# A change to a kernel

A Trainium2 kernel in raw Bass. Each change is traced through the code before it is run; then its result is given, and at the end why.

## The inputs

From the reference program:

~~~python
kernel_name = 'mk_recurrent_d1_jaxref_r2_ae2d22'
~~~

The reference program's inputs, by name, type and shape:

~~~text
L0_attn_x: float32 [4, 1024, 1024]
L0_attn_wq: float32 [1024, 1024]
L0_attn_wk: float32 [256, 1024]
L0_attn_wv: float32 [256, 1024]
L0_attn_wo: float32 [1024, 1024]
L0_ffn_in_gamma: float32 [1024]
L0_ffn_in_beta: float32 [1024]
L0_ffn_agg_w: float32 [1024, 1024]
L0_ffn_agg_b: float32 [1024]
L0_ffn_pn_gamma: float32 [1024]
L0_ffn_pn_beta: float32 [1024]
L0_ffn_d1_w: float32 [1024, 4096]
L0_ffn_d1_b: float32 [4096]
L0_ffn_d2_w: float32 [4096, 1024]
L0_ffn_d2_b: float32 [1024]
L0_ffn_bc_w: float32 [1024, 1024]
L0_ffn_bc_b: float32 [1024]
L0_ffn_gate_w: float32 [1024, 1024]
L0_ffn_gate_b: float32 [1024]
L0_ffn_out_gamma: float32 [1024]
L0_ffn_out_beta: float32 [1024]
~~~

## The kernel

This version passes the check below. Parts that the changes do not touch are left out, as marked.

~~~python
from contextlib import ExitStack
import numpy as np
import concourse.bass as bass
from concourse import mybir
F32 = mybir.dt.float32
F32R = mybir.dt.float32r
BF16 = mybir.dt.bfloat16
ALU = mybir.AluOpType
ACT = mybir.ActivationFunctionType
AX = mybir.AxisListType
P = 128
B, T, D = 4, 1024, 1024
H, KV, HD = 32, 8, 32
REP = H // KV
FF = 4096
STEPS = 4
KT = D // P
NT = T // P
HALF = T // 2
EO = HD // 2
PAIRS = H // 8
GROUPS = B * KV
CH = FF // D
SCALE = HD ** -0.5
NEG = -1.0e30
EPS_X, EPS_F = 1e-5, 1e-6
# ... lines 27 to 35 left out
PROB_W = [1280, 3328]
ST = score_units(0) + score_units(1)
NST = len(ST)
HALF_ST = len(score_units(0))
# ... lines 40 to 46 left out
MX = max_units()
NMX = len(MX)
MX_HALF = sum(1 for i, _, _ in MX if i < 4)
# ... lines 50 to 64 left out
16: mx 7
17: ss 1, rc 1, pv 1 0
19: mx 8, l0, lc, ge
# ... lines 68 to 81 stand in the diff
"""
def group_plan():
    at = [[] for _ in range(NST)]
# ... lines 85 to 97 left out
MX_LATE = 20
NADD = 7
# ... lines 100 to 102 left out
A0 = 6
def build_kernel(nc, x, wqT, wkT, wvT, woT, in_g, in_b, agg_w, agg_b, pn_g, pn_b, d1_w, d1_b, d2_w, d2_b,
# ... lines 105 to 107 left out
    xt_d = dram("xt_scratch", (B, 2, P, KT, T), F32)
    q_d = dram("q_scratch", (B * PAIRS, 2, 2, P, T), F32)
    k_d = dram("k_scratch", (B, 2, 2, P, T), F32)
    v_d = dram("v_scratch", (GROUPS, P, NT, HD), F32)
    y_d = dram("y_scratch", (1 + GROUPS, P, T), F32)
    with ExitStack() as outer:
        def osb(name, shape, dt):
            return outer.enter_context(nc.sbuf_tensor(name, shape, dt))
        ident = osb("ident", [P, P], F32)
        ident16 = osb("ident16", [P, P], BF16)
# ... lines 118 to 131 stand in the diff
    WN = QK + 256 + KV * HD
    with ExitStack() as ctx:
        def sb(name, shape, dt):
            return ctx.enter_context(nc.sbuf_tensor(name, shape, dt))
        def ps(name, shape, dt):
            return ctx.enter_context(nc.psum_tensor(name, shape, dt))
        def sem(name):
            return ctx.enter_context(nc.semaphore(name))
        w1 = sb("w1", [P, KT, WN], F32R)
        w2 = sb("w2", [P, KT, WN], F32R)
        xin = sb("xin", [P, 4, D], F32)
# ... lines 143 to 147 left out
        vo = sb("vo", [P, KV, 4, HD], F32)
        bst = sb("bst", [P, 4, 2, 6], F32)
# ... lines 150 to 155 stand in the diff
        const_ready = sem("p_const")
        w_in, w1_done, w2_done = [sem(f"p_w_in{i}") for i in range(4)], sem("p_w1"), sem("p_w2")
# ... lines 158 to 160 left out
        tr_done, x1_done, x2_done = sem("p_tr"), sem("p_x1"), sem("p_x2")
        xt_out = [sem(f"p_xt_out{i}") for i in range(2)]
# ... lines 163 to 168 stand in the diff
        vof = vo[:].rearrange("p g t d -> p (g t d)")
        wst = [(rtf[:, 0:QK], rtf[:, QK:WN]), (csf[:, 0:QK], csf[:, QK:WN]),
# ... lines 171 to 177 left out
        def _(sp):
# ... lines 179 to 187 left out
            sp.wait_ge(tr_done, KT)
            sp.dma_start(xin[:], x_block(1)).then_inc(x_in, 16)
            def turn(b, final):
                for half in range(2):
                    n = 2 * b + half
                    sp.wait_ge(x2_done, KT * n + KT)
# ... lines 194 to 199 stand in the diff
                        for part, r in enumerate((r1, r2)):
                            sp.dma_start(dst[bass.ds(blk, 1), part, :, :, half * HALF:(half + 1) * HALF]
                                         .rearrange("a e p t -> (a p) e t"), f32(r[:])).then_inc(r_out, 16)
                    if not final:
                        sp.wait_ge(tr_done, KT * n + 2 * KT)
                        sp.dma_start(xin[:], x_block(n + 2)).then_inc(x_in, 16)
                    sp.wait_ge(vo_done, 4 * n + 4 + 2)
                    sp.dma_start(v_d[bass.ds(b * KV, KV), :, half * 4:half * 4 + 4, :].rearrange("g p t d -> p g (t d)"),
                                 vo[:].rearrange("p g t d -> p g (t d)")).then_inc(v_out, 16)
# ... lines 209 to 217 left out
        def _(pool):
# ... lines 219 to 235 left out
            def turn(b, final):
                for half in range(2):
                    n = 2 * b + half
                    if not (final and half):
                        rstd_of(n + 1)
# ... lines 241 to 246 stand in the diff
        @block.scalar
        def _(act):
            def round_x(m, par, k):
                act.wait_ge(tr_done, KT * m + k + 1)
                nc.scalar.activation(xt[0][par][:, k, :], tr[k % 2][:], ACT.Copy).then_inc(x1_done, 1)
# ... lines 252 to 257 left out
            def turn(b, final):
# ... lines 259 to 282 left out
        def _(dve):
# ... lines 284 to 299 left out
            def normalise(m):
                dve.wait_ge(rstd_done, m + 1)
                for t in range(4):
                    nc.vector.tensor_scalar(xin[:, t, :], xin[:, t, :], mv[:, t, 0:1], rstd[:, t:t + 1],
                                            ALU.subtract, ALU.mult).then_inc(xn_done, 1)
            def rest_x(m, par, k):
# ... lines 306 to 311 stand in the diff
                dve.wait_ge(w1_done, k + 1)
                for place, (c0, c1) in enumerate(parts):
                    last = nc.vector.tensor_tensor(w2[:, k, c0:c1], wst[k % NW][place], f32(w1[:, k, c0:c1]), ALU.subtract)
# ... lines 315 to 317 left out
            def turn(b, final):
                for half in range(2):
                    n = 2 * b + half
                    tok = slice(half * HALF, (half + 1) * HALF)
                    for q in range(NP):
# ... lines 323 to 333 left out
                        nc.vector.tensor_tensor(rt[:, 0, :], rt[:, 0, :], rt[:, 2, :], ALU.subtract)
# ... lines 335 to 340 stand in the diff
            with dve.Fori(0, B - 1) as b:
                turn(b, False)
            turn(B - 1, True)
        @block.tensor
        def _(pe):
# ... lines 346 to 365 left out
            def turn(b, final):
                for half in range(2):
                    n = 2 * b + half
                    xs = [lambda k, p=p: xt[p][half][:, k, :] for p in range(2)]
                    pe.wait_ge(x2_done, KT * n + KT)
                    for q in range(NP):
                        bank = eo[(half + q) % 2]
                        pe.wait_ge(mul_done, NP * n + q + 1)
                        for e in range(2):
                            c0 = q * 256 + e * P
                            last = product(bank[:, e, :], [lambda k, w=w: w[:, k, c0:c0 + P] for w in ws], xs)
                            if e == 1:
# ... lines 378 to 381 stand in the diff
                        pe.wait_ge(vo_done, 4 * n + t + 1)
                        last = product(pv[t % 2][:, 0:KV * HD],
                                       [lambda k, p=p: xt[p][half][:, k, t * P:(t + 1) * P] for p in range(2)],
                                       [lambda k, w=w: w[:, k, QK + 256:WN] for w in ws])
                        last.then_inc(v_done, 1)
                        for k in x_tiles(NP + t, final and half):
                            transpose_x(n + 1, k)
            with pe.Fori(0, B - 1) as b:
                turn(b, False)
            turn(B - 1, True)
# ... lines 392 to 399 stand in the diff
            return ctx.enter_context(nc.sbuf_tensor(name, shape, dt))
        def ps(name, shape, dt):
            return ctx.enter_context(nc.psum_tensor(name, shape, dt))
        def sem(name):
            return ctx.enter_context(nc.semaphore(name))
# ... lines 405 to 407 left out
        pr = [sb(f"pr{i}", [P, REP, PROB_W[i]], F32) for i in range(2)]
# ... lines 409 to 411 left out
        mx = [sb(f"mx{i}", [P, NT, REP], F32) for i in range(2)]
        mt = [sb(f"mt{i}", [REP, HALF], F32R) for i in range(2)]
# ... lines 414 to 418 left out
        fsb = sb("fsb", [P, HALF], F32)
        fr = sb("fr", [P, KT, B], F32)
        hpre = sb("hpre", [P, KT, B], F32)
# ... lines 422 to 428 stand in the diff
        s2 = sb("s2", [P, B], F32)
        ve = sb("f_ve", [P, B], F32)
        rs = sb("f_rs", [P, B], F32)
        onesd = sb("onesd", [P, P], F32)
# ... lines 433 to 443 stand in the diff
        trp = ps("trp", [P, 512], F32)
        k_in = [sem(f"a_k_in{i}") for i in range(2)]
        q0_in = [sem(f"a_q0_in{i}") for i in range(2)]
        q1_in = [sem(f"a_q1_in{i}") for i in range(2)]
        v_in = [sem(f"a_v_in{i}") for i in range(2)]
        m_in = [sem(f"a_m_in{i}") for i in range(4)]
        w_in = [sem(f"a_w_in{i}") for i in range(2)]
# ... lines 451 to 457 stand in the diff
        st_done, act_done, add_done, add0_done = sem("a_st"), sem("a_act"), sem("a_add"), sem("a_add0")
        mx_done, mx_free = sem("a_mx"), sem("a_mx_free")
        pv_done, ys_done = sem("a_pv"), sem("a_ys")
        tr_full, tr_free = sem("a_tr_full"), sem("a_tr_free")
# ... lines 462 to 485 stand in the diff
                sp.dma_start(vs[par][:], v_d[bass.ds(m, 1)].rearrange("a p t d -> (a p) t d")).then_inc(v_in[par], 16)
            def load_w(burst, src):
                for kh in range(2):
                    sp.dma_start(wch[burst][:, 2 * kh:2 * kh + 2, :], src(kh * 512 + burst * 256)
                                 .rearrange("(k p) n -> p k n", p=P)).then_inc(w_in[burst], 16)
            def whole(w):
                return lambda r: w[r:r + 256, :]
# ... lines 493 to 496 left out
            def load_q(half, par, blk):
                done = (q0_in, q1_in)[half][par]
                for p0, part in ((0, 0), (HD, 0), (2 * HD, 1)):
                    sp.dma_start(f32(qs[par][p0:p0 + HD, :, half * HALF:(half + 1) * HALF]),
                                 q_d[bass.ds(blk, 1), part].rearrange("a e (f g) t -> (a e f) g t", g=2 * REP)
                                 [:, par * REP:(par + 1) * REP, half * HALF:(half + 1) * HALF]).then_inc(done, 16)
            def load_k(par, m):
                for p0, np_, part in ((0, 2 * HD, slice(0, 2)), (2 * HD, HD, slice(0, 1))):
                    sp.dma_start(f32(ks[par][p0:p0 + np_]), k_d[bass.ds(m // KV, 1), part]
                                 .rearrange("a r e (f g) t -> (a r e f) g t", g=KV)[:, bass.ds(m % KV, 1), :]
                                 .rearrange("p g t -> p (g t)")).then_inc(k_in[par], 16)
            def move_mt(half, par):
                sp.dma_start(f32(qs[par][QR:QR + 1, :, half * HALF:(half + 1) * HALF]),
                             f32(mt[half][:])).then_inc(m_in[2 * half + par], 16)
# ... lines 511 to 530 stand in the diff
                    sp.dma_start(fbias[64 * nb + r:64 * nb + r + 1, :], bc_b[:, nb * HALF:(nb + 1) * HALF]).then_inc(c_in, 16)
            sp.wait_ge(tr_full, 3)
            load_w(0, whole(d1_w[:, 0:D]))
            sp.wait_ge(tr_full, 4)
            load_w(1, whole(d1_w[:, 0:D]))
# ... lines 536 to 601 stand in the diff
            def normalise(half, n):
                pool.wait_ge(ys_done, 2 * n + 3 - half)
                pool.wait_ge(rc_done, 2 * n + 2 - half)
                nc.gpsimd.tensor_tensor(ys[half][:], ys[half][:], rinv[half][:], ALU.mult).then_inc(yn_done, 1)
            def late_additions(n):
                for k, j in enumerate((5, 6, 7)):
                    at, c0 = prob_piece(1, j)
                    pool.wait_ge(act_done, NST * n + LAST_UNIT[(1, j)] + 1 - NST + A0)
# ... lines 610 to 616 stand in the diff
                pool.wait_ge(tr_full, tb)
                for j in (1, 2, 3):
# ... lines 619 to 621 left out
                    pool.wait_ge(act_done, NST * n + LAST_UNIT[(0, j)] + 1 + A0)
# ... lines 623 to 646 left out
        def _(act):
            def copy_burst(tu):
                act.wait_ge(tr_full, tu + 1)
                nc.scalar.activation(fsb[:], trp[:], ACT.Copy).then_inc(tr_free, 1)
            def max_rows(half, tu):
                act.wait_ge(tr_full, tu + 1)
                nc.scalar.activation(mt[half][:], trp[0:REP, :], ACT.Copy).then_inc(tr_free, 1)
            def copy_y(half, k, pieces):
                act.wait_ge(pv_done, pieces)
                act.wait_ge(y_out[half], 16 * k + 1)
# ... lines 657 to 663 stand in the diff
                for u, (half, j, i) in enumerate(ST):
                    act.wait_ge(st_done, NST * n + u + 2)
                    if u == 0:
                        act.wait_ge(tr_full, tb)
                    if u == HALF_ST:
                        act.wait_ge(pv_done, NPV * n + 1)
# ... lines 670 to 674 left out
                    nc.scalar.activation(pr[half][:, :, at:at + P], stp[u % 2][:].rearrange("p (h t) -> p h t", h=REP),
                                         ACT.Exp, scale=SCALE).then_inc(act_done, 1)
                    for e in ACT_PLAN[u]:
                        if e[0] == "fc":
# ... lines 679 to 685 stand in the diff
                                act.wait_ge(m_in[2], (it + 1) * 16)
                            else:
                                act.wait_ge(st_done, n * NST + 1)
                            max_rows(e[1], tb + use[e])
                        elif e[0] == "ge" and par == 0:
                            act.wait_ge(hp_done, it + 1)
# ... lines 692 to 698 stand in the diff
        @block.vector
        def _(dve):
            links = {"n": 0}
            def link(ins, base):
                links["n"] += 1
                ins.then_inc(link_s, 1)
                dve.wait_ge(link_s, base + links["n"])
            def bc(ap, n):
                return ap.unsqueeze(2).to_broadcast([ap.shape[0], ap.shape[1], n])
# ... lines 708 to 717 stand in the diff
            def layernorm_var(tu):
                dve.wait_ge(tr_full, tu + 1)
                nc.vector.tensor_scalar(ve[:], trp[:, 0:B], EPS_F, None, ALU.add).then_inc(tr_free, 1)
# ... lines 721 to 725 left out
            def reciprocals(half, k, tu):
                dve.wait_ge(tr_full, tu + 1)
                nc.vector.transpose(sq_t[:].rearrange("p a u -> p (a u)"), trp[:]).then_inc(tr_free, 1)
                dve.wait_ge(tr_free, tu + 2)
                nc.vector.reciprocal(rr[half][:], sq_t[:, :, 0]).then_inc(rr_done, 1)
                dve.wait_ge(yn_done, 2 * k + 2 - half)
                dve.wait_ge(rr_done, 2 * k + 2 - half)
                nc.vector.transpose(rinv[half][:], rr[half][:].unsqueeze(2).to_broadcast([P, SPREAD, SQUARE])
                                    ).then_inc(rc_done, 1)
            def row_max(k, count, par):
# ... lines 736 to 738 left out
                w, step = (i + 1) * P, 2 * HALF // per
# ... lines 740 to 744 left out
            def add_burst(tu):
                dve.wait_ge(tr_full, tu + 1)
                nc.vector.tensor_tensor(fsb[:], trp[:], fsb[:], ALU.add).then_inc(tr_free, 1)
            def chunk_out(tu, base):
                dve.wait_ge(tr_full, tu + 1)
                v = trp[:].rearrange("p (c n k r) -> p n c r k", c=4, n=2, k=2)
                for nb in range(2):
# ... lines 752 to 787 stand in the diff
                elif step == 4:
                    layernorm_var(6)
                    layernorm_scale(0, 0)
# ... lines 791 to 797 stand in the diff
                    links["n"] = 0
                n = it * 2 + par
                tb = trb(s, c, par)
                for slot in PLAN:
# ... lines 802 to 807 stand in the diff
                        elif e[0] == "fs":
                            add_burst(tb + use["fb"])
                        elif e[0] == "ft":
                            chunk_out(tb + use["ft"], base)
# ... lines 812 to 821 stand in the diff
                        elif e[0] == "lv" and "l1" in use:
                            layernorm_var(tb + use["l1"])
                        elif e[0] == "lt" and "l1" in use:
                            layernorm_scale(s + 1, base)
# ... lines 826 to 836 stand in the diff
                i, h0, per = MX[k]
                if not first:
                    pe.wait_ge(mx_free, count - 1)
                bank, step = mxp[k % 2], 2 * HALF // per
# ... lines 841 to 865 left out
            def prob_sums(half, tu):
                fill(tu)
                pieces = [(acc, 0, HALF)] if half == 1 else [(pr[0], 0, P), (acc0, P, HALF)]
                for src, c0, c1 in pieces:
                    for h in range(REP):
                        last = nc.tensor.matmul(trp[h * HD:(h + 1) * HD, c0:c1], ones[:], src[:, h, 0:c1 - c0],
                                                start=True, stop=True)
                last.then_inc(tr_full, 1)
            def fill(tu):
                pe.wait_ge(tr_free, tu + 1)
# ... lines 876 to 880 left out
            def burst(which, tu, src, calls, parts=(0, 1)):
                if parts[0] == 0:
                    fill(tu)
                    pe.wait_ge(w_in[which], calls)
                for kk in parts:
                    for nb in range(2):
                        for kh in range(2):
                            r = 32 * (2 * nb + kh)
                            last = nc.tensor.matmul(trp[r:r + 32, :], src[:, kh * 4 + which * 2 + kk, :],
                                                    wch[which][:, 2 * kh + kk, nb * HALF:(nb + 1) * HALF],
                                                    start=(kk == 0), stop=(kk == 1))
                if parts[-1] == 1:
                    last.then_inc(tr_full, 1)
            def burst_transpose(tu):
                fill(tu)
                for cc in range(4):
                    last = nc.tensor.transpose(trp[:, cc * P:(cc + 1) * P], fsb[:, cc * P:(cc + 1) * P], ident[:])
                last.then_inc(tr_full, 1)
            def mean(tu, v, count):
# ... lines 900 to 920 stand in the diff
                elif k == 10:
                    burst_transpose(4)
                elif k == 12:
                    mean(5, s1, 1)
# ... lines 925 to 936 stand in the diff
                for u in range(NST):
                    if u == 0:
                        pe.wait_ge(m_in[par], (it + 1) * 16)
                    if u == HALF_ST:
                        pe.wait_ge(m_in[2 + par], (it + 1) * 16)
                    scores(u, n * NST + u, par)
                    for e in PLAN[u]:
# ... lines 944 to 955 left out
                        elif e[0] == "ss":
                            if e[1] == 1:
                                pe.wait_ge(add_done, NADD * n + 4)
                            else:
                                pe.wait_ge(add0_done, 3 * n + 3)
# ... lines 961 to 973 stand in the diff
                            else:
                                pe.wait_ge(mx_free, (n + 1) * NMX + MX_HALF)
                                max_transpose(0, tb + use[e], 1 - par)
# ... lines 977 to 985 left out
                        elif e[0] in ("l0", "l1") and e[0] in use:
                            k = int(e[0] == "l1")
                            mean(tb + use[e[0]], s2 if k else s1, (s + 1) * 2 + k + 1)
            turns(pe, turn)
# ... lines 990 to 1003 stand in the diff
                for nb in range(2):
                    last = nc.tensor.matmul(mxp[b % 2][:, nb * HALF:(nb + 1) * HALF], picks[:, (2 * b + nb) * P:(2 * b + nb + 1) * P],
                                            fsb[:], start=True, stop=True)
# ... lines 1007 to 1009 left out
def output_phase(nc, x, woT, gate_w, gate_b, out_g, out_b, xt_d, y_d, mhalf, bcast, out):
    TILES = B * NT
    with ExitStack() as ctx:
        def sb(name, shape, dt):
            return ctx.enter_context(nc.sbuf_tensor(name, shape, dt))
        def ps(name, shape, dt):
            return ctx.enter_context(nc.psum_tensor(name, shape, dt))
        def sem(name):
            return ctx.enter_context(nc.semaphore(name))
# ... lines 1019 to 1029 left out
        bst = sb("o_bst", [P, 2, 6], F32)
        mv = sb("o_mv", [P, 2], F32)
        ve = sb("o_ve", [P, 1], F32)
        rstd = sb("o_rstd", [P, 2], F32)
# ... lines 1034 to 1042 left out
            sem(f"o_{i}") for i in ("gb", "gate", "z", "sig", "a", "o_free"))
# ... lines 1044 to 1112 left out
        def _(dve):
# ... lines 1114 to 1123 left out
            with dve.Fori(0, TILES // 2) as m:
                for par in range(2):
                    n = m * 2 + par
                    A, C, X = a[par], c[par], xs[par]
                    count = {"n": 0}
                    def link(ins):
                        count["n"] += 1
                        ins.then_inc(link_s, 1)
                        dve.wait_ge(link_s, n * LINKS + count["n"])
# ... lines 1133 to 1200 left out
    pick = np.zeros((P, 2 * B, P), np.float32)
# ... lines 1202 to 1211 left out
    rope_c, rope_s = rope_tables()
# ... lines 1213 to 1235 left out
~~~

## The check

Each version is built for the chip and then run in the instruction-level simulator with its race detector on. The run must end, and the outputs must be finite and agree with the reference within bounds. A version can fail by a data race, a semaphore race, a deadlock, NaN or inf, wrong values, a read of memory that it has not written, or a refusal by the build. The simulator fills memory that was never written with NaN and refuses most reads of bytes that still belong to an earlier tile. The race detector takes semaphore waits and drains, with what follows from them, as order. Queue order serves between TensorE's matmuls and transposes, except in the row-tile case below; on another engine it does not order a compute instruction's write after an earlier compute instruction's read, whatever the distance. It also counts as data races, when nothing orders them, two engines on one PSUM bank and 32-partition quadrant, reads included; two matmuls from different row tiles of one tiling mode into one bank and quadrant; and two Pool instructions in which different Q7 cores both read or both write the same 16 partitions, the cores being counted from each operand's start partition. A wait on an engine's compute instruction covers its earlier compute instructions. Most reads of SBUF or PSUM bytes last written under another tensor's name are refused, padding included.

## Change 1, to the kernel above

~~~diff
--- before.py
+++ after.py
@@ -68,14 +68,14 @@
 20: mx 9
 21: ss 0, rc 0, pv 1 1
 22: mx 10, mx 11
-23: mx 12
+23: mx 12, ga, gc
 24: mx 13, l1, lv
 25: mx 14
 26: mt 0, pv 1 2
 27: mx 15
 28: mx 16
 29: mx 17
-31: mx 18
+31: mx 18, gb, gs
 32: lt
 34: pv 1 3, pv 1 4, pv 1 5
 35: mx 19
@@ -118,14 +118,15 @@
         mask_q = osb("mask_q", [P, T], BF16)
         mask_k = osb("mask_k", [P, P], BF16)
         mhalf = osb("mhalf", [P, 4], F32)
-        project_phase(nc, x, wqT, wkT, wvT, rope_c, rope_s, xt_d, q_d, k_d, v_d,
-                      ident, ident16, mask_q, mask_k, mhalf)
+        xlt = osb("xlt", [P, KT, B], F32)
+        project_phase(nc, x, wqT, wkT, wvT, in_g, in_b, rope_c, rope_s, xt_d, q_d, k_d, v_d,
+                      ident, ident16, mask_q, mask_k, mhalf, xlt)
         bcast = osb("bcast", [P, B, D], F32)
-        attention_phase(nc, x, in_g, in_b, agg_w, agg_b, pn_g, pn_b, d1_w, d1_b, d2_w, d2_b, bc_b, pick,
-                        q_d, k_d, v_d, y_d, ident, ident16, mask_q, mask_k, mhalf, bcast)
+        attention_phase(nc, agg_w, agg_b, pn_g, pn_b, d1_w, d1_b, d2_w, d2_b, bc_b, pick,
+                        q_d, k_d, v_d, y_d, ident, ident16, mask_q, mask_k, mhalf, bcast, xlt)
         output_phase(nc, x, woT, gate_w, gate_b, out_g, out_b, xt_d, y_d, mhalf, bcast, out)
-def project_phase(nc, x, wqT, wkT, wvT, rope_c, rope_s, xt_d, q_d, k_d, v_d,
-                  ident, ident16, mask_q, mask_k, mhalf):
+def project_phase(nc, x, wqT, wkT, wvT, in_g, in_b, rope_c, rope_s, xt_d, q_d, k_d, v_d,
+                  ident, ident16, mask_q, mask_k, mhalf, xlt):
     NB = 2 * B
     NP = PAIRS + 1
     QK = PAIRS * 256
@@ -150,6 +151,8 @@
         mv = sb("mv", [P, 4, 2], F32)
         ve = sb("ve", [P, 4], F32)
         rstd = sb("rstd", [P, 4], F32)
+        xl, gl, bl = (xin[0:B, r, :] for r in range(3))
+        lst, lmv, lve, lrs = bst[0:B, 0, :, :], mv[0:B, 0, :], ve[0:B, 0:1], rstd[0:B, 0:1]
         tr = [ps(f"tr{i}", [P, HALF], F32) for i in range(2)]
         eo = [ps(f"eo{i}", [P, 2, HALF], F32) for i in range(2)]
         pv = [ps(f"pv{i}", [P, 512], F32) for i in range(2)]
@@ -163,6 +166,8 @@
         pair_done, mul_done, rope_done = sem("p_pair"), sem("p_mul"), sem("p_rope")
         r1_done, r2_done, r_out = sem("p_r1"), sem("p_r2"), sem("p_r_out")
         v_done, vo_done, v_out = sem("p_v"), sem("p_vo"), sem("p_v_out")
+        xl_in, gb_in, l_link, l_ve, l_rs = sem("p_xl_in"), sem("p_gb_in"), sem("p_l_link"), sem("p_l_ve"), sem("p_l_rs")
+        xl_done, xlt_full, xlt_done = sem("p_xl"), sem("p_xlt_full"), sem("p_xlt")
         block = ctx.enter_context(nc.Block())
         rtf, csf = (v[:].rearrange("p a t -> p (a t)") for v in (rt, cs))
         r1f, r2f = (f32(v[:]).rearrange("p a t -> p (a t)") for v in (r1, r2))
@@ -194,6 +199,11 @@
                     for p in range(2):
                         sp.dma_start(xt_d[bass.ds(b, 1), p, :, :, half * HALF:(half + 1) * HALF]
                                      .rearrange("a p k t -> (a p) k t"), f32(xt[p][half][:])).then_inc(xt_out[half], 16)
+                    if final and half:
+                        sp.wait_ge(tr_done, KT * NB)
+                        sp.dma_start(xl, x.rearrange("(b t) d -> b t d", b=B)[:, T - 1, :]).then_inc(xl_in, 16)
+                        for dst, v in ((gl, in_g), (bl, in_b)):
+                            sp.dma_start(dst, v.partition_broadcast(B)).then_inc(gb_in, 16)
                     for q in range(NP):
                         sp.wait_ge(r2_done, NP * n + q + 2)
                         dst, blk = (q_d, b * PAIRS + q) if q < PAIRS else (k_d, b)
@@ -241,6 +251,10 @@
                     for q in range(NP):
                         pool.wait_ge(r1_done, NP * n + q + 1)
                         nc.gpsimd.tensor_tensor(r2[:], rt[:, 0:2, :], f32(r1[:]), ALU.subtract).then_inc(r2_done, 1)
+                        if final and half and q == 1:
+                            for k in range(2):
+                                pool.wait_ge(l_ve, k + 1)
+                                nc.gpsimd.tensor_tensor(lrs, lve, mhalf[0:B, 0:1], ALU.pow).then_inc(l_rs, 1)
             with pool.Fori(0, B - 1) as b:
                 turn(b, False)
             turn(B - 1, True)
@@ -306,6 +320,24 @@
                 dve.wait_ge(x1_done, KT * m + k + 1)
                 nc.vector.tensor_tensor(xt[1][par][:, k, :], tr[k % 2][:], f32(xt[0][par][:, k, :]),
                                         ALU.subtract).then_inc(x2_done, 1)
+            def last_tokens():
+                links = {"n": 0}
+                def link(ins):
+                    links["n"] += 1
+                    ins.then_inc(l_link, 1)
+                    dve.wait_ge(l_link, links["n"])
+                dve.wait_ge(xl_in, 16)
+                for k, eps in enumerate((EPS_X, EPS_F)):
+                    for c in range(2):
+                        last = nc.vector.bn_stats(lst[:, c, :], xl[:, c * 512:(c + 1) * 512])
+                    link(last)
+                    link(nc.vector.bn_aggr(lmv, lst.rearrange("p a b -> p (a b)")))
+                    nc.vector.tensor_scalar(lve, lmv[:, 1:2], eps, None, ALU.add).then_inc(l_ve, 1)
+                    dve.wait_ge(l_rs, k + 1)
+                    link(nc.vector.tensor_scalar(xl, xl, lmv[:, 0:1], lrs, ALU.subtract, ALU.mult))
+                dve.wait_ge(gb_in, 32)
+                link(nc.vector.tensor_tensor(xl, xl, gl, ALU.mult))
+                nc.vector.tensor_tensor(xl, xl, bl, ALU.add).then_inc(xl_done, 1)
             statistics(0)
             normalise(0)
             for k in range(KT):
@@ -335,6 +367,11 @@
                         nc.vector.tensor_tensor(rt[:, 1, :], rt[:, 1, :], rt[:, 3, :], ALU.add).then_inc(rope_done, 1)
                         if q == 0 and not (final and half):
                             statistics(n + 1)
+                        if q == 1 and final and half:
+                            last_tokens()
+                        if q == 3 and final and half:
+                            dve.wait_ge(xlt_full, 1)
+                            nc.vector.tensor_copy(xlt[:], tr[0][:, 0:KT * B].rearrange("p (k r) -> p k r", r=B)).then_inc(xlt_done, 1)
                     for t in range(4):
                         for k in x_tiles(NP + t, final and half):
                             rest_x(n + 1, 1 - half, k)
@@ -376,6 +413,11 @@
                             last = product(bank[:, e, :], [lambda k, w=w: w[:, k, c0:c0 + P] for w in ws], xs)
                             if e == 1:
                                 last.then_inc(pair_done, 1)
+                        if q == 3 and final and half:
+                            pe.wait_ge(xl_done, 1)
+                            for k in range(KT):
+                                last = nc.tensor.transpose(tr[0][:, k * B:(k + 1) * B], xl[:, k * P:(k + 1) * P], ident[0:B, 0:B])
+                            last.then_inc(xlt_full, 1)
                             for k in x_tiles(q, final and half)[e:e + 1]:
                                 transpose_x(n + 1, k)
                     for t in range(4):
@@ -392,8 +434,8 @@
 X_TR = [[], [], [0, 1], [2, 3], [4, 5], [6], [7], [], []]
 def x_tiles(step, last_block):
     return [] if last_block else X_TR[step]
-def attention_phase(nc, x, in_g, in_b, agg_w, agg_b, pn_g, pn_b, d1_w, d1_b, d2_w, d2_b, bc_b, pick,
-                    q_d, k_d, v_d, y_d, ident, ident16, mask_q, mask_k, mhalf, bcast):
+def attention_phase(nc, agg_w, agg_b, pn_g, pn_b, d1_w, d1_b, d2_w, d2_b, bc_b, pick,
+                    q_d, k_d, v_d, y_d, ident, ident16, mask_q, mask_k, mhalf, bcast, xlt):
     QR = 3 * HD
     with ExitStack() as ctx:
         def sb(name, shape, dt):
@@ -422,7 +464,8 @@
         b1c = sb("b1c", [P, KT], F32)
         t_in = sb("t_in", [P, KT, 32], F32)
         h_in = sb("h_in", [P, KT, 32], F32)
-        th = sb("th", [P, KT, B], F32)
+        th32 = sb("th", [P, KT, 32], F32)
+        th = th32[:, :, 0:B]
         cen = sb("cen", [P, KT, B], F32)
         sq = sb("sq", [P, KT, B], F32)
         s1 = sb("s1", [P, B], F32)
@@ -433,11 +476,6 @@
         fvec = sb("fvec", [P, 4, KT], F32)
         fbias = sb("fbias", [P, HALF], F32)
         picks = pr[0][:, 0, 0:2 * B * P]
-        lst = sb("lst", [B, 2, 6], F32)
-        lmv = sb("lmv", [B, 2], F32)
-        lve = sb("lve", [B, 1], F32)
-        lrs = sb("lrs", [B, 1], F32)
-        xl, gl, bl = (pr[0][0:B, r, 0:D] for r in range(3))
         mxp = [ps(f"mxp{i}", [P, 2 * HALF], F32) for i in range(2)]
         stp = [ps(f"stp{i}", [P, HALF], F32) for i in range(2)]
         yp = ps("yp", [P, HALF], F32)
@@ -451,7 +489,6 @@
         y_out = [sem(f"a_y_out{i}") for i in range(2)]
         rr_done, rc_done, yn_done = sem("a_rr"), sem("a_rc"), sem("a_yn")
         b1_in, c_in = sem("a_b1_in"), sem("a_c_in")
-        xl_in, gb_in = sem("a_xl_in"), sem("a_gb_in")
         issue_v = sem("a_issue_v")
         init, init_p = sem("a_init"), sem("a_init_p")
         pick_done, bcast_done = sem("a_pick"), sem("a_bcast")
@@ -462,24 +499,29 @@
         hp_done, h_done, t_done = sem("a_hp"), sem("a_h"), sem("a_t")
         ln_sum, ln_rs = sem("a_ln_sum"), sem("a_ln_rs")
         link_s = sem("a_link")
-        l_ve, l_rs = sem("a_l_ve"), sem("a_l_rs")
         block = ctx.enter_context(nc.Block())
         TR0 = 7
         TR_STEP = NT * TRN + 2
         def trb(s, c, par):
             return TR0 + s * TR_STEP + (2 * c + par) * TRN
         uses = [{"fa": 0, ("mt", 1): 1, "fb": 2, "ft": 3, ("ss", 1): 4, ("ss", 0): 5, ("mt", 0): 6},
-                {"fa": 0, ("mt", 1): 1, "fb": 2, "ft": 3, ("ss", 1): 4, "l0": 5, ("ss", 0): 6, "l1": 7, ("mt", 0): 8}]
+                {"fa": 0, ("mt", 1): 1, "fb": 2, "ft": 3, ("ss", 1): 4, "l0": 5, ("ss", 0): 6, "l1": 7, ("mt", 0): 8},
+                {"fa": 0, ("mt", 1): 1, "fb": 2, "ft": 3, ("ss", 1): 4, ("ss", 0): 5, "ga": 6, "gb": 7}]
         def turns(engine, turn):
-            with engine.Fori(0, STEPS) as s:
+            with engine.Fori(0, STEPS - 1) as s:
                 with engine.Fori(0, CH - 1) as c:
                     for par in range(2):
                         turn(s, c, par, uses[0])
                 for par in range(2):
                     turn(s, CH - 1, par, uses[par])
+            with engine.Fori(0, CH - 1) as c:
+                for par in range(2):
+                    turn(STEPS - 1, c, par, uses[0])
+            for par in range(2):
+                turn(STEPS - 1, CH - 1, par, uses[2 * par], 2 - par)
         def products(e, n):
             return NPV * n + PV_ORDER.index(e) + 2
-        LAST = TR0 + STEPS * TR_STEP
+        LAST = trb(STEPS - 1, CH - 1, 1) + len(uses[2])
         @block.sync
         def _(sp):
             def load_v(par, m):
@@ -511,20 +553,15 @@
             def store_y(half, slot):
                 sp.dma_start(y_d[bass.ds(slot, 1), :, half * HALF:(half + 1) * HALF]
                              .rearrange("a p t -> (a p) t"), ys[half][:]).then_inc(y_out[half], 16)
-            xlast = x.rearrange("(b t) d -> b t d", b=B)[:, T - 1, :]
-            sp.dma_start(xl, xlast).then_inc(xl_in, 16)
-            for r in range(B):
-                sp.dma_start(gl[r:r + 1, :], in_g).then_inc(gb_in, 16)
-                sp.dma_start(bl[r:r + 1, :], in_b).then_inc(gb_in, 16)
             load_k(0, 0)
             load_q(0, 0, 0)
             load_q(1, 0, 0)
-            load_v(0, 0)
+            load_w(0, whole(agg_w))
+            load_w(1, whole(agg_w))
             for r, v in enumerate((agg_b, pn_g, pn_b, d2_b)):
                 sp.dma_start(fvec[:, r, :], v).then_inc(c_in, 16)
             sp.dma_start(b1c[:], d1_b[0]).then_inc(b1_in, 16)
-            load_w(0, whole(agg_w))
-            load_w(1, whole(agg_w))
+            load_v(0, 0)
             sp.wait_ge(init, 1)
             for nb in range(2):
                 for r in range(B):
@@ -536,66 +573,66 @@
             sp.wait_ge(tr_free, 3)
             move_mt(0, 0)
             load_q(0, 1, 0)
-            def turn(s, c, par, use):
+            def turn(s, c, par, use, left=3):
                 it = s * CH + c
                 n = it * 2 + par
                 nxt = 1 - par
                 tb = trb(s, c, par)
-                sp.wait_ge(st_done, NST * n + 1)
-                load_k(nxt, (n + 1) % GROUPS)
-                load_q(1, nxt, it if par == 0 else (it + 1) % (GROUPS // 2))
-                sp.wait_ge(pv_done, products((1, 7), n))
-                load_v(nxt, (n + 1) % GROUPS)
+                if left > 1:
+                    sp.wait_ge(st_done, NST * n + 1)
+                    load_k(nxt, n + 1)
+                    load_q(1, nxt, it + par)
+                    sp.wait_ge(pv_done, products((1, 7), n))
+                    load_v(nxt, n + 1)
                 sp.wait_ge(tr_free, tb + use[("mt", 1)] + 2)
                 move_mt(1, par)
                 cn = (c + par) % CH
                 cw = (cn + CH * ((it + 1) // (STEPS * CH))) % (CH + 1)
                 sp.wait_ge(tr_full, tb + use["fa"] + 1)
                 load_w(0, d2_chunk(c) if par == 0 else d1_chunk(cw))
-                sp.wait_ge(st_done, NST * n + HALF_ST + 1)
-                load_q(0, par, (it + 1) % (GROUPS // 2))
+                if left > 2:
+                    sp.wait_ge(st_done, NST * n + HALF_ST + 1)
+                    load_q(0, par, it + 1)
                 sp.wait_ge(tr_full, tb + use["fb"] + 1)
                 load_w(1, d2_chunk(c) if par == 0 else d1_chunk(cw))
-                if par == 1:
+                if par == 1 and left > 1:
                     sp.wait_ge(hp_done, it + 1)
                     sp.dma_start(b1c[:], d1_b[bass.ds(cn, 1)].rearrange("a p k -> (a p) k")).then_inc(b1_in, 16)
                 sp.wait_ge(yn_done, 2 * n + 3)
                 store_y(1, n)
-                sp.wait_ge(tr_free, tb + use[("mt", 0)] + 2)
-                move_mt(0, nxt)
+                if left > 1:
+                    sp.wait_ge(tr_free, tb + use[("mt", 0)] + 2)
+                    move_mt(0, nxt)
                 sp.wait_ge(yn_done, 2 * n + 4)
                 store_y(0, n + 1)
             turns(sp, turn)
-            sp.wait_ge(tr_full, LAST)
+            sp.wait_ge(tr_full, LAST - len(uses[2]) + uses[2][("ss", 0)] + 1)
             sp.dma_start(picks, pick).then_inc(c_in, 16)
             sp.wait_ge(yn_done, 2 * GROUPS + 3)
             store_y(1, GROUPS)
             for half in range(2):
                 sp.wait_ge(y_out[half], 16 * (GROUPS + half) + 1)
             for par in range(2):
-                sp.wait_ge(v_in[par], 16 * (GROUPS // 2 + (1 - par)))
+                sp.wait_ge(v_in[par], 16 * (GROUPS // 2))
                 sp.wait_ge(w_in[par], 32 * (GROUPS + 2))
-                sp.wait_ge(k_in[par], 32 * (GROUPS // 2 + (1 - par)))
-                sp.wait_ge(q0_in[par], 48 * (GROUPS // 2 + 1))
-                sp.wait_ge(q1_in[par], 48 * (GROUPS // 2 + (1 - par)))
-            sp.wait_ge(m_in[0], 16 * (GROUPS // 2 + 1))
-            sp.wait_ge(b1_in, 16 * (GROUPS // 2 + 1))
+                sp.wait_ge(k_in[par], 32 * (GROUPS // 2))
+                sp.wait_ge(q0_in[par], 48 * (GROUPS // 2))
+                sp.wait_ge(q1_in[par], 48 * (GROUPS // 2))
+            sp.wait_ge(b1_in, 16 * (GROUPS // 2))
         @block.gpsimd
         def _(pool):
             nc.gpsimd.memset(fbias[:], 0.0).then_inc(init, 1)
-            for t in (t_in, h_in):
+            for t in (t_in, h_in, th32):
                 nc.gpsimd.memset(t[:], 0.0).then_inc(init, 1)
             nc.gpsimd.memset(onesd[:], 1.0 / D).then_inc(init, 1)
-            for k in range(2):
-                pool.wait_ge(l_ve, k + 1)
-                nc.gpsimd.tensor_tensor(lrs[:], lve[:], mhalf[0:B, 0:1], ALU.pow).then_inc(l_rs, 1)
             for i in range(2):
-                pool.wait_ge(init, 4 + i)
+                pool.wait_ge(init, 5 + i)
                 nc.gpsimd.memset(f32(ks[i][QR:QR + 1, :]), -1.0).then_inc(init, 1)
-            pool.wait_ge(init, 6)
+            pool.wait_ge(init, 7)
             nc.gpsimd.memset(vs[1][:], 1.0).then_inc(init, 1)
             nc.gpsimd.memset(ones[:], 1.0).then_inc(init, 1)
             nc.gpsimd.memset(acc[:], 1.0).then_inc(init_p, 1)
+            nc.gpsimd.memset(pr[1][:, :, PROB_W[1] - 768:], 1.0).then_inc(init_p, 1)
             def ln_pool(k, tu):
                 pool.wait_ge(tr_free, tu + 2)
                 nc.gpsimd.tensor_tensor(rs[:], ve[:], mhalf[:], ALU.pow).then_inc(ln_rs, 1)
@@ -610,7 +647,7 @@
                     pool.wait_ge(add_done, NADD * n + k + 1)
                     nc.gpsimd.tensor_tensor(acc[:, :, c0:HALF], acc[:, :, c0:HALF], pr[1][:, :, at:at + HALF - c0],
                                             ALU.add).then_inc(add_done, 1)
-            def turn(s, c, par, use):
+            def turn(s, c, par, use, left=3):
                 n = (s * CH + c) * 2 + par
                 tb = trb(s, c, par)
                 late_additions(n)
@@ -657,7 +694,7 @@
                 nc.scalar.activation(ys[half][:], yp[:], ACT.Copy).then_inc(ys_done, 1)
             max_rows(0, 1)
             copy_burst(2)
-            def turn(s, c, par, use):
+            def turn(s, c, par, use, left=3):
                 it = s * CH + c
                 n = it * 2 + par
                 tb = trb(s, c, par)
@@ -679,7 +716,12 @@
                             copy_burst(tb + use["fa"])
                         elif e[0] == "cy":
                             copy_y(e[1], n, products((1, 7) if e[1] else (0, 3), n))
+                        elif e[0] == "gc":
+                            if "ga" in use:
+                                copy_burst(tb + use["ga"])
                         elif e[0] == "mt":
+                            if e not in use:
+                                continue
                             if e[1] == 0:
                                 act.wait_ge(m_in[par], (it + 1) * 16)
                             elif par == 1:
@@ -692,7 +734,6 @@
                             nc.scalar.activation(h_in[:, :, 0:B], hpre[:], ACT.Gelu).then_inc(h_done, 1)
             turns(act, turn)
             copy_y(1, GROUPS, products((1, 7), GROUPS))
-            copy_burst(LAST)
             for b in range(B):
                 act.wait_ge(pick_done, b + 1)
                 nc.scalar.activation(bcast[:, b, :], mxp[b % 2][:], ACT.Copy).then_inc(bcast_done, 1)
@@ -708,10 +749,10 @@
             def rows(ap):
                 return ap.unsqueeze(1).to_broadcast([P, KT, B])
             def layernorm_sum():
-                nc.vector.tensor_reduce(s1[:], th[:].rearrange("p k r -> p r k"), AX.X, ALU.add).then_inc(ln_sum, 1)
+                nc.vector.tensor_reduce(s1[:], th.rearrange("p k r -> p r k"), AX.X, ALU.add).then_inc(ln_sum, 1)
             def layernorm_centre(tu, base):
                 dve.wait_ge(tr_full, tu + 1)
-                nc.vector.tensor_tensor(cen[:], th[:], rows(trp[:, 0:B]), ALU.subtract).then_inc(tr_free, 1)
+                nc.vector.tensor_tensor(cen[:], th, rows(trp[:, 0:B]), ALU.subtract).then_inc(tr_free, 1)
                 dve.wait_ge(tr_free, tu + 2)
                 link(nc.vector.tensor_tensor(sq[:], cen[:], cen[:], ALU.mult), base)
                 nc.vector.tensor_reduce(s2[:], sq[:].rearrange("p k r -> p r k"), AX.X, ALU.add).then_inc(ln_sum, 1)
@@ -752,36 +793,20 @@
                     last = nc.vector.tensor_reduce(fr[:, 4 * nb:4 * nb + 4, :], v[:, nb, :, 0:B, :], AX.X, ALU.add)
                 last.then_inc(tr_free, 1)
                 dve.wait_ge(tr_free, tu + 2)
-            for w, v in ((st_done, 1), (pv_done, 1), (add_done, 1), (ys_done, 1), (tr_free, 1), (act_done, A0),
+            for w, v in ((st_done, 1), (pv_done, 1), (add_done, 1), (ys_done, 1), (tr_free, 2), (tr_full, 1), (act_done, A0),
                          (y_out[0], 1), (y_out[1], 1), (yn_done, 2)):
                 dve.sem_inc(w, v)
-            dve.wait_ge(xl_in, 16)
-            for k, eps in enumerate((EPS_X, EPS_F)):
-                for cc in range(2):
-                    last = nc.vector.bn_stats(lst[:, cc, :], xl[:, cc * 512:(cc + 1) * 512])
-                link(last, 0)
-                link(nc.vector.bn_aggr(lmv[:], lst[:].rearrange("p a b -> p (a b)")), 0)
-                nc.vector.tensor_scalar(lve[:], lmv[:, 1:2], eps, None, ALU.add).then_inc(l_ve, 1)
-                dve.wait_ge(l_rs, k + 1)
-                link(nc.vector.tensor_scalar(xl, xl, lmv[:, 0:1], lrs[:], ALU.subtract, ALU.mult), 0)
-            dve.wait_ge(gb_in, 128)
-            link(nc.vector.tensor_tensor(xl, xl, gl, ALU.mult), 0)
-            nc.vector.tensor_tensor(xl, xl, bl, ALU.add).then_inc(t_done, 1)
-            nc.vector.memset(pr[1][:, :, PROB_W[1] - 768:], 1.0).then_inc(init_p, 1)
-            steps = {MX_HALF: 0, 8: 1, 10: 2, 12: 3, 14: 4}
+            dve.wait_ge(init, 5)
+            nc.vector.tensor_copy(t_in[:, :, 0:B], xlt[:]).then_inc(t_done, 1)
+            steps = {8: 1, 10: 2, 12: 3, 14: 4}
             for k in range(MX_LATE + 1):
                 step = steps.get(k)
-                if step == 0:
-                    dve.wait_ge(tr_full, 1)
-                    dve.wait_ge(init, 4)
-                    nc.vector.tensor_copy(t_in[:, :, 0:B], trp[:, 0:KT * B].rearrange("p (k r) -> p k r", r=B)
-                                          ).then_inc(tr_free, 1)
-                elif step == 1:
+                if step == 1:
                     add_burst(3)
                 elif step == 2:
                     chunk_out(4, 0)
                     dve.wait_ge(c_in, 16 * 12)
-                    link(nc.vector.tensor_tensor(th[:], fr[:], bc(fvec[:, 0, :], B), ALU.add), 0)
+                    link(nc.vector.tensor_tensor(th, fr[:], bc(fvec[:, 0, :], B), ALU.add), 0)
                     layernorm_sum()
                 elif step == 3:
                     layernorm_centre(5, 0)
@@ -791,7 +816,7 @@
                 if k < MX_LATE:
                     row_max(k, k, 0)
             BASE = links["n"]
-            def turn(s, c, par, use):
+            def turn(s, c, par, use, left=3):
                 it = s * CH + c
                 base = it * LINKS_TURN + s * LINKS_STEP + BASE
                 if par == 0:
@@ -802,6 +827,8 @@
                     for e in slot:
                         if e[0] == "mx":
                             ahead = e[1] < MX_LATE
+                            if ahead and left == 1:
+                                continue
                             row_max(e[1], (n + ahead) * NMX + e[1], 1 - par if ahead else par)
                         elif e[0] == "rc":
                             reciprocals(e[1], n, tb + use[("ss", e[1])])
@@ -812,10 +839,17 @@
                             if par == 0:
                                 dve.wait_ge(b1_in, (it + 1) * 16)
                                 nc.vector.tensor_tensor(hpre[:], fr[:], bc(b1c[:], B), ALU.add).then_inc(hp_done, 1)
+                            elif left > 1:
+                                link(nc.vector.tensor_tensor(th, th, fr[:], ALU.add), base)
                             else:
-                                link(nc.vector.tensor_tensor(th[:], th[:], fr[:], ALU.add), base)
+                                links["n"] += 1
+                                nc.vector.tensor_tensor(th, th, fr[:], ALU.add).then_inc(t_done, 1)
+                        elif e[0] == "gs" and "gb" in use:
+                            add_burst(tb + use["gb"])
+                            dve.wait_ge(tr_free, tb + use["gb"] + 2)
+                            nc.vector.tensor_tensor(fsb[:], fsb[:], fbias[:], ALU.add).then_inc(t_done, 1)
                         elif e[0] == "ls" and "l0" in use:
-                            link(nc.vector.tensor_tensor(th[:], th[:], bc(fvec[:, 3, :], B), ALU.add), base)
+                            link(nc.vector.tensor_tensor(th, th, bc(fvec[:, 3, :], B), ALU.add), base)
                             layernorm_sum()
                         elif e[0] == "lc" and "l0" in use:
                             layernorm_centre(tb + use["l0"], base)
@@ -826,11 +860,7 @@
                 if par == 1:
                     assert links["n"] == LINKS_TURN + ("l0" in use) * LINKS_STEP, links["n"]
             turns(dve, turn)
-            nc.vector.tensor_copy(h_in[:, :, 0:B], th[:]).then_inc(t_done, 1)
-            add_burst(LAST + 1)
-            dve.wait_ge(tr_free, LAST + 3)
-            nc.vector.tensor_tensor(fsb[:], fsb[:], fbias[:], ALU.add).then_inc(t_done, 1)
-            reciprocals(1, GROUPS, LAST + 2)
+            reciprocals(1, GROUPS, LAST)
         @block.tensor
         def _(pe):
             def scores_max(k, count, par, first=False):
@@ -900,21 +930,15 @@
                 fill(tu)
                 pe.wait_ge(ln_sum, count)
                 nc.tensor.matmul(trp[:, 0:B], onesd[:], v[:], start=True, stop=True).then_inc(tr_full, 1)
-            def x_last():
-                pe.wait_ge(t_done, 1)
-                fill(0)
-                for k in range(KT):
-                    last = nc.tensor.transpose(trp[:, k * B:(k + 1) * B], xl[:, k * P:(k + 1) * P], ident[0:B, 0:B])
-                last.then_inc(tr_full, 1)
             pe.wait_ge(k_in[0], 32)
             pe.wait_ge(q0_in[0], 48)
             for k in range(MX_LATE):
                 if k == MX_HALF:
                     pe.wait_ge(q1_in[0], 48)
-                    x_last()
                     pe.wait_ge(mx_free, MX_HALF)
                     max_transpose(0, 1, 0)
                 elif k == 7:
+                    pe.wait_ge(t_done, 1)
                     burst(0, 2, t_in, 32)
                 elif k == 8:
                     burst(1, 3, t_in, 32)
@@ -925,12 +949,12 @@
                 elif k == 13:
                     mean(6, s2, 2)
                 scores_max(k, k, 0, first=k < 2)
-            pe.wait_ge(init, 8)
+            pe.wait_ge(init, 9)
             pe.wait_ge(init_p, 2)
             for h in range(REP):
                 last = nc.tensor.matmul(yp[h * HD:(h + 1) * HD, :], ones[:], acc[:, h, :], start=True, stop=False)
             last.then_inc(init_p, 1)
-            def turn(s, c, par, use):
+            def turn(s, c, par, use, left=3):
                 it = s * CH + c
                 n = it * 2 + par
                 tb = trb(s, c, par)
@@ -961,13 +985,20 @@
                             prob_sums(e[1], tb + use[("ss", e[1])])
                         elif e[0] == "mx":
                             ahead = e[1] < MX_LATE
+                            if ahead and left == 1:
+                                continue
                             if e[1] == 0:
                                 pe.wait_ge(k_in[1 - par], (it + 1 + par) * 32)
                                 pe.wait_ge(q0_in[1 - par], (it + 1 + par) * 48)
                             if e[1] == MX_HALF:
                                 pe.wait_ge(q1_in[1 - par], (it + 1 + par) * 48)
                             scores_max(e[1], (n + ahead) * NMX + e[1], 1 - par if ahead else par)
-                        elif e[0] == "mt":
+                        elif e[0] == "ga" and "ga" in use:
+                            pe.wait_ge(t_done, STEPS + 2)
+                            burst(0, tb + use["ga"], th32, (GROUPS + 2) * 32)
+                        elif e[0] == "gb" and "gb" in use:
+                            burst(1, tb + use["gb"], th32, (GROUPS + 2) * 32)
+                        elif e[0] == "mt" and e in use:
                             if e[1] == 1:
                                 pe.wait_ge(mx_free, (n + 1) * NMX)
                                 max_transpose(1, tb + use[e], par)
@@ -990,14 +1021,11 @@
             pe.wait_ge(act_done, GROUPS * NST + A0)
             values(1, 6, 1)
             values(1, 7, 1)
+            pe.wait_ge(add_done, NADD * GROUPS + 4)
+            prob_sums(1, LAST)
+            pe.wait_ge(mx_free, GROUPS * NMX)
+            pe.wait_ge(c_in, 16 * 13)
             pe.wait_ge(t_done, STEPS + 3)
-            burst(0, LAST, h_in, (GROUPS + 2) * 32)
-            burst(1, LAST + 1, h_in, (GROUPS + 2) * 32)
-            pe.wait_ge(add_done, NADD * GROUPS + 4)
-            prob_sums(1, LAST + 2)
-            pe.wait_ge(mx_free, GROUPS * NMX + MX_LATE)
-            pe.wait_ge(c_in, 16 * 13)
-            pe.wait_ge(t_done, STEPS + 4)
             for b in range(B):
                 if b >= 2:
                     pe.wait_ge(bcast_done, b - 1)
~~~

### Trace

1. Hunks in order.
 - Plan text: slot 23 gains `ga, gc`, slot 31 gains `gb, gs`.
 - Top level: `xlt` [P, KT, B] F32 is allocated and passed on; arguments move between the phases.
 - Project allocations: views `xl, gl, bl` of `xin`, and `lst, lmv, lve, lrs` of `bst, mv, ve, rstd`.
 - Project semaphores: eight new ones, from `p_xl_in` to `p_xlt`.
 - Project sync: loads of `xl, gl, bl` after `tr_done >= KT * NB`.
 - Project Pool: two `pow` instructions at q == 1 of the last half.
 - Project Vector: `last_tokens`, and a copy of `tr[0]` into `xlt`.
 - Project TensorE: an `if q == 3 and final and half:` block of transposes into `tr[0]`, set among the lines of the q loop.
 - Attention allocations: `th32`, old `lst`/`xl` names and semaphores removed, `uses[2]`, `turns` split, `LAST` changed.
 - Attention sync: load order, `left` guards, final waits.
 - Attention Pool: memset counts; `pr[1]` memset moves in from Vector.
 - Attention ScalarE: `gc` copy, `mt` skip. Vector: `xlt` copy, `gs`, `left` guards. TensorE: `x_last` removed, `ga`/`gb` bursts, tail reordered.

2. Plan text and top level. `xlt` costs KT * B * 4 = 8 * 4 * 4 = 128 bytes per partition. It is made by `osb`, so it outlives the project phase, and the name written in project is the one read in attention. Small growth; closed.

3. Project views. `xl` is `xin[0:4, 0, :]`, 4 partitions by 1024. Are its bytes still in use? The load waits `tr_done >= KT * NB` = 64, which means every transpose of `xin` has completed, provided that the count reaches 64. Whether it does is settled by the TensorE lines, in step 6.

4. Project sync, Pool and Vector for the last block. `last_tokens` waits `xl_in` 16, links bn_stats to bn_aggr through `l_link`, raises `l_ve`, then waits `l_rs`. Pool waits `l_ve` k + 1 at q == 1, after `r2` of q == 1, whose `r1_done` does not depend on the Vector code following `rope_done` at q == 1 except through already issued work. Vector sends `rope_done` before entering `last_tokens`. The link counts run 1, 2, 3 per pass and the last multiplication follows `gb_in` 32, matching two loads of 16. These orders look sound on their own.

5. Project TensorE, indentation. In the listing, `for e in range(2):` stands at 24 spaces and its body, `c0 = ...`, `last = product(...)`, `if e == 1:`, at 28. The kept line `for k in x_tiles(q, final and half)[e:e + 1]:` also stands at 28 and uses `e`, so before the change it was part of the e loop. The inserted `if q == 3 and final and half:` stands at 24, which ends the e loop. Its own body, `pe.wait_ge(xl_done, 1)` to `last.then_inc(xlt_full, 1)`, stands at 28. Which block owns the kept `for k in x_tiles` line afterwards? It follows directly at 28, so it belongs to the new `if`. Python accepts this without complaint, since `e` still holds 1.

6. Consequence by hand. NP = PAIRS + 1 = 5. `X_TR = [[], [], [0, 1], [2, 3], [4, 5], [6], [7], [], []]`.
 - Before: q = 2 issued tiles 0 and 1 (e = 0 and 1), q = 3 tiles 2 and 3, q = 4 tiles 4 and 5; then t = 0 (index 5) tile 6 and t = 1 (index 6) tile 7. Eight transposes per half.
 - After, n = 0 (b = 0, half 0, final False): the new `if` is false for every q, so tiles 0 to 5 of block 1 are never issued. Only the t loop issues `transpose_x(1, 6)` and `transpose_x(1, 7)`.
 - After, a middle half such as n = 3: the same two tiles only.
 - After, n = 7: the `if` is true at q == 3, but `x_tiles(3, True)` returns [], so nothing comes back there either.

7. Does anything else transpose `xin`? The only other calls of `transpose_x` would be the prologue for block 0, in left-out lines. The sync wait `sp.wait_ge(tr_done, KT)` before loading block 1 fits a prologue of 8, so `tr_done` stands at 8 when n = 0 begins.

8. Following n = 0 to n = 1. Vector normalises block 1, then ScalarE runs `round_x(1, ...)`, which waits `tr_done >= KT * 1 + k + 1`, that is 9 for k = 0 up to 16 for k = 7. TensorE offers at most two further increments, reaching 10. If the left-out head of `transpose_x` waits for its bank to be drained by the preceding tile's `x2_done`, it stops even at tile 6; if not, it reaches 10 at t = 1. The second reading is followed next.

9. With 10: `round_x` passes k = 0 and k = 1 and then waits for 11. `rest_x` likewise waits `x1_done` 11. `x2_done` stays at or below 10. The next half on TensorE begins `pe.wait_ge(x2_done, KT * n + KT)` with n = 1, a wait for 16. TensorE waits for Vector, Vector waits for `x1_done`, ScalarE waits for `tr_done` from TensorE. The cycle is closed and nobody can add an increment. Sync is also stopped, at `tr_done >= KT * n + 2 * KT` = 16 for the n = 0 reload of `xin`.

10. Could a data race come first among tiles 6 and 7? `round_x` and `rest_x` read `tr[k % 2]`; tile 6 takes bank parity 0 and tile 7 parity 1. TensorE has waited `x2_done >= 8` at n = 0, so earlier readers of both banks are finished. The read for k = 0 waits 9, after tile 6, and for k = 1 waits 10, after tile 7. The data would be of wrong tiles, but the accesses are ordered, and no output emerges from them.

11. Attention hunks, briefly. Pool memsets: `fbias`, three tensors and `onesd` give `init` 5, then waits 5 and 6 for the `ks` rows, 7, and finally 9, matching `pe.wait_ge(init, 9)`. `uses[2]` has 8 entries, so `LAST` = `trb(3, 7, 1)` + 8, and the picks load waits `LAST - 8 + 5 + 1`, the completion of `("ss", 0)`. `th32` needs 8 * 32 * 4 = 1024 bytes against 128. `xlt` replaces the old transposed reading of `trp`, with `tr_full` 1 and `tr_free` 2 seeded in its place. No refusal shows here.

12. Weighing. Step 9 holds on every schedule, in the first loop trip of the first phase, before any attention line can run. The TensorE transposes of tiles 0 to 5 have been drawn into the inserted `if`, and the projection should stall at block 1. The forecast is a deadlock.

Verdict before the run: it deadlocks (chance of passing: 2 in 100).

### Result

The version deadlocked.

~~~text
DeadlockException: Deadlock detected!
simulate(): machine quiescent with 43 timeline(s) still parked — deadlock:
  core 0 I-11346: parked on SemWait { wait: SyncWait { sync_type: semaphore, id: 123, ant_name: Some("p_r2"), wait_mode: sem_ge_reg, wait_value: None, wait_reg: Some("SP_tmp_140") }, receive_overhead_ns: 0 }
  core 0 I-1563: parked on SemWait { wait: SyncWait { sync_type: semaphore, id: 120, ant_name: Some("p_mul"), wait_mode: sem_ge_reg, wait_value: None, wait_reg: Some("PE_tmp_1560") }, receive_overhead_ns: 29 }
~~~

## Trying a fix

Steps 5 and 6 found it: `transpose_x` moved under the inserted `if`. The message shows TensorE parked on `p_mul`, not `x2_done` as step 9 says, and Sync on `p_r2`; likely Vector stalls in the first half. The repair must return the tile loop to the `e` loop.

~~~diff
--- before.py
+++ after.py
@@ -414,4 +414,6 @@
                             if e == 1:
                                 last.then_inc(pair_done, 1)
+                            for k in x_tiles(q, final and half)[e:e + 1]:
+                                transpose_x(n + 1, k)
                         if q == 3 and final and half:
                             pe.wait_ge(xl_done, 1)
@@ -419,6 +421,4 @@
                                 last = nc.tensor.transpose(tr[0][:, k * B:(k + 1) * B], xl[:, k * P:(k + 1) * P], ident[0:B, 0:B])
                             last.then_inc(xlt_full, 1)
-                            for k in x_tiles(q, final and half)[e:e + 1]:
-                                transpose_x(n + 1, k)
                     for t in range(4):
                         pe.wait_ge(vo_done, 4 * n + t + 1)
~~~

Each half again issues tiles 0 to 5 in the `e` loop and 6 and 7 in the `t` loop, so `tr_done` can reach 64. In the last half `x_tiles` is empty, so the added transposes find `tr[0]` drained after `x2_done` 64, and `xl_done` comes from q == 1. The attention counts, with 34 loads per `w_in` and `t_done` 6 and 7, agree by hand. A fault in a left-out line that the stall hid is the remaining risk. Chance of passing: 88 in 100.

The patched version passed the check.

The pass confirms the patch, though the patched version was not run on a chip. It cures the fault and gives up nothing of the change: the `xlt` transposes stay at q == 3 of the last half. In the forecast, "Each half again issues tiles 0 to 5" is false for the last half, where `x_tiles` returns `[]`. The stall of Vector was a guess at left-out lines, and the forecast's `t_done` counts also rest on left-out lines.

## Why change 1 failed

The deciding rule comes from the code: a semaphore whose increments were never emitted cannot meet its wait. Before the change, the kept line stood directly under the body of `for e in range(2):`, so each pass of that loop took its own slice of `x_tiles` and the increments were emitted. A chip would hang as well; the Trainium skill's page on debugging hangs names unsatisfiable semaphore waits as a cause.

The trace in hindsight. The forecast of a deadlock was right. Steps 5 and 6 decided it.

Step 9, "With 10: `round_x` passes k = 0 and k = 1", is false: TensorE is parked on `p_mul` inside the q loop of n = 0, since the q loop of n = 1 stands behind a wait for `x2_done` 16, which at most ten transposes cannot meet. So tiles 6 and 7 are not issued and `tr_done` gets no increment from the loop; the waits for 11 in step 9 are not reached either. Step 9's "Sync is also stopped, at `tr_done`" is false: sync stands at the `r2_done` wait, which precedes that one. Step 8's "it reaches 10 at t = 1" fails likewise. TensorE also never comes to the wait for 16 with which step 9 closes its cycle, so step 12's "Step 9 holds on every schedule" is false.

Step 4, "run 1, 2, 3 per pass": `links` is not reset, so the second pass counts 4, 5, 6. Step 6, "Eight transposes per half": the last half issues none, as `x_tiles` returns `[]` there. Step 11, "`trb(3, 7, 1)`": CH is 4096 / 1024 = 4, so it is `trb(3, 3, 1)`.

Steps 7 and 8 rested on left-out lines. The patched version passed with the attention hunks as the change wrote them, so the stall hid no second fault that the check finds.

To carry over. When a block is inserted among Python loop bodies that emit instructions, check by indentation which block owns the kept lines after it, and count whether the increments they emit still reach every wait.
